# A change to a kernel

A Trainium2 kernel in raw Bass. Each change is traced through the code before it is run; then its result is given, and at the end why.

## The inputs

From the reference program:

~~~python
kernel_name = 'mk_xattn_ffn_d4_seqx_r8_fb5c23'
~~~

The reference program's inputs, by name, type and shape:

~~~text
x: float32 [128, 64, 128]
ctx_1024: float32 [128, 64, 128]
itok_SxS2_0_2016: int32 [64, 64]
mask_BxS2_ff1: float32 [128, 64]
mask_Bx1x1xS2_if1: int32 [128, 1, 1, 64]
L0_xattn_igate_w: float32 [8, 384]
L0_xattn_igate_b: float32 [8]
L0_xattn_fgate_w: float32 [8, 384]
L0_xattn_fgate_b: float32 [8]
L0_xattn_rpe: float32 [2017, 128]
L0_xattn_ln_w: float32 [128]
L0_xattn_ln_b: float32 [128]
L0_ffn_wf: float32 [128, 128]
L0_ffn_uf: float32 [128, 128]
L0_ffn_bf: float32 [128]
L0_ffn_wi: float32 [128, 128]
L0_ffn_ui: float32 [128, 128]
L0_ffn_bi: float32 [128]
L0_ffn_wc: float32 [128, 128]
L0_ffn_uc: float32 [128, 128]
L0_ffn_bc: float32 [128]
L0_ffn_wo: float32 [128, 128]
L0_ffn_uo: float32 [128, 128]
L0_ffn_bo: float32 [128]
L0_ffn_in_c: float32 [128]
L1_xattn_Wq: float32 [128, 16, 64]
L1_xattn_bq: float32 [16, 64]
L1_xattn_Wk: float32 [128, 16, 64]
L1_xattn_bk: float32 [16, 64]
L1_xattn_Wv: float32 [128, 16, 64]
L1_xattn_bv: float32 [16, 64]
L1_xattn_Wo: float32 [16, 64, 128]
L1_xattn_bo: float32 [128]
L1_ffn_Wr: float32 [8, 128]
L1_ffn_We: float32 [8, 128, 128]
L2_xattn_wq: float32 [128, 128]
L2_xattn_wk: float32 [128, 128]
L2_xattn_wv: float32 [128, 128]
L2_xattn_ln_gamma: float32 [128]
L2_xattn_ln_beta: float32 [128]
L2_xattn_dense_w: float32 [128, 128]
L2_xattn_dense_b: float32 [128]
L2_ffn_W_router: float32 [128, 4]
L2_ffn_W1: float32 [4, 128, 512]
L2_ffn_b1: float32 [4, 512]
L2_ffn_Wo: float32 [512, 128]
L2_ffn_bo: float32 [128]
L2_ffn_ln_gamma: float32 [128]
L2_ffn_ln_beta: float32 [128]
L3_xattn_Wq: float32 [128, 128]
L3_xattn_Wk: float32 [128, 128]
L3_xattn_Wv: float32 [128, 128]
L3_xattn_Wo: float32 [128, 128]
L3_ffn_gate_w: float32 [128, 8]
L3_ffn_fc_w: float32 [8, 128, 512]
L3_ffn_proj_w: float32 [8, 512, 128]
~~~

## The kernel

This version passes the check below. Parts that the changes do not touch are left out, as marked.

~~~python
from contextlib import ExitStack
import concourse.bass as bass
from concourse import mybir
F32 = mybir.dt.float32
BF16 = mybir.dt.bfloat16
I32 = mybir.dt.int32
ALU = mybir.AluOpType
ACT = mybir.ActivationFunctionType
AX_X = mybir.AxisListType.X
ds = bass.ds
P = 128
B, S, D = 128, 64, 128
TOK = B * S
NT = TOK // P
NG = NT // 4
GW = 4 * P
LN_EPS = 1e-5
H0, C0 = 8, 16
H1, C1 = 16, 64
HP1 = H1 // 2
# ... lines 21 to 25 left out
def tile_of(t, i):
    return t[:, ds(i, 1), :].rearrange("p a w -> p (a w)")
def tiles_of(t, i, n):
    return t[:, ds(i, n), :]
def skewed(eng, units, front, back):
    front(0, 0, 0)
    with eng.Fori(0, units // 2 - 1) as j:
        front(2 * j + 1, 1, j)
        back(2 * j, 0, j)
        front(2 * j + 2, 0, j + 1)
        back(2 * j + 1, 1, j)
    last = units // 2 - 1
    front(units - 1, 1, last)
    back(units - 2, 0, last)
    back(units - 1, 1, last)
def two_slots(eng, units, body):
    with eng.Fori(0, units // 2) as j:
        body(2 * j, 0, j)
        body(2 * j + 1, 1, j)
def pipelined(eng, units, steps):
    deepest = max(lag for lag, _ in steps)
    full = (deepest + 1) // 2 * 2
    def one_round(n, j=None):
        for lag, step in steps:
            if j is not None:
                step(2 * j + (n - lag), (n - lag) % 2, j + (n - lag) // 2)
            elif 0 <= n - lag < units:
                step(n - lag, (n - lag) % 2, (n - lag) // 2)
    for n in range(full):
        one_round(n)
    with eng.Fori(0, (units - full) // 2) as j:
# ... lines 57 to 62 stand in the diff
    with eng.Fori(0, units // 2 - 1) as j:
        second(2 * j, 0, j)
        first(2 * j + 1, 1, j)
        third(2 * j, 0, j)
        second(2 * j + 1, 1, j)
        first(2 * j + 2, 0, j + 1)
        third(2 * j + 1, 1, j)
    last = units // 2 - 1
    second(units - 2, 0, last)
    first(units - 1, 1, last)
    third(units - 2, 0, last)
    second(units - 1, 1, last)
    third(units - 1, 1, last)
class Chain:
    def __init__(self, eng, sem, base=0):
        self.eng, self.sem, self.base, self.n = eng, sem, base, 0
    def __call__(self, ins):
        self.n += 1
        ins.then_inc(self.sem, 1)
        self.eng.wait_ge(self.sem, self.base + self.n)
def free_at(u):
    return u + 1
def done_at(u, n=2):
    return u + 1 + n
def bcast_mid(ap, n):
    return ap.rearrange("p (a w) -> p a w", a=1).broadcast_to([ap.shape[0], n, ap.shape[1]])
def bcast_in(ap, n):
    return ap.rearrange("p (w a) -> p w a", a=1).broadcast_to([ap.shape[0], ap.shape[1], n])
class Stage:
# ... lines 92 to 101 left out
    def sb(self, name, shape, dt=F32):
        return self.ctx.enter_context(self.nc.sbuf_tensor(f"{self.name}_{name}", shape, dt))
    def ps(self, name, shape, dt=F32):
        return self.ctx.enter_context(self.nc.psum_tensor(f"{self.name}_{name}", shape, dt))
    def sem(self, name):
        self.sems.append(self.nc.alloc_semaphore(name=f"{self.name}_{name}"))
        return self.sems[-1]
class Resident:
    pass
def stage_setup(nc, R, A):
    with Stage(nc, "setup") as st:
        loaded, made, zeroed = st.sem("loaded"), st.sem("made"), st.sem("zeroed")
        with nc.Block() as block:
            @block.sync
            def _(sp):
                sp.dma_start(R.X[:], A["x"].rearrange("(i p) d -> p i d", p=P)).then_inc(loaded, 16)
                sp.wait_ge(loaded, 16)
            @block.vector
            def _(dve):
# ... lines 121 to 125 left out
                for h in range(2):
                    rows = slice(64 * h, 64 * h + 64)
                    for t in (R.same2, R.tri_incl, R.tri_strict):
                        dve.memset(t[rows, 64 * h:64 * h + 64], 1.0).then_inc(zeroed, 1)
                    dve.memset(R.vmask[rows, :, h, :], 1.0).then_inc(zeroed, 1)
# ... lines 131 to 133 left out
            def _(gp):
# ... lines 135 to 143 left out
                for h in range(2):
                    rows = slice(64 * h, 64 * h + 64)
# ... lines 146 to 159 left out
def stage_stats(nc, R, name, src=None, eps=LN_EPS):
    src = R.X if src is None else src
    with Stage(nc, name) as st:
        raw, t0, t1 = R.stats, R.t0, R.t1
        chain, rooted, var_ready = st.sem("chain"), st.sem("rooted"), st.sem("var_ready")
        with nc.Block() as block:
            @block.vector
            def _(dve):
                with dve.Fori(0, NG) as g:
                    for k in range(4):
                        i = g * 4 + k
                        dve.bn_stats(tile_of(raw, i), tile_of(src, i)).then_inc(chain, 1)
                dve.wait_ge(chain, NT)
                m0, v0, m1, v1 = (raw[:, :, c] for c in (1, 2, 4, 5))
                dve.tensor_tensor(R.mean[:], m0, m1, ALU.add).then_inc(chain, 1)
                dve.tensor_tensor(t0[:], m0, m1, ALU.subtract).then_inc(chain, 1)
                dve.tensor_tensor(t1[:], v0, v1, ALU.add).then_inc(chain, 1)
                dve.wait_ge(chain, NT + 3)
                dve.tensor_scalar(R.mean[:], R.mean[:], 0.5, None, ALU.mult).then_inc(chain, 1)
# ... lines 179 to 189 left out
def stage_norm_T(nc, R, name, w=None, E=0, logits=None, ctxT=None, w_ctx=(), bias=None):
    with Stage(nc, name) as st:
        xh = st.sb("xh", [P, 2, 4, P])
        ps = [st.ps(f"ps{k}", [P, GW]) for k in range(2)]
        normed, turned, moved = (st.sem(n) for n in ("normed", "turned", "moved"))
# ... lines 195 to 198 left out
            wload, prod, taken, ready = (st.sem(n) for n in ("wload", "prod", "taken", "ready"))
        if ctxT is not None:
# ... lines 201 to 203 left out
            cload = [st.sem(f"cload{k}") for k in range(2)]
        n_loads = 16 * (1 + (len(w_ctx) + 1 if ctxT is not None else 0))
        with nc.Block() as block:
            if w is not None:
                @block.sync
                def _(sp):
                    sp.dma_start(ws[:], w).then_inc(wload, 16)
                    if ctxT is not None:
# ... lines 212 to 214 left out
                        def body(g, s, j):
                            sp.wait_ge(prod, free_at(g))
                            sp.dma_start(cs[:, s, :], ctxT[:, ds(g * GW, GW)]).then_inc(cload[s], 16)
# ... lines 218 to 312 left out
def stage_hop(nc, R, A):
    NV = S // 2
# ... lines 315 to 317 left out
        rows = st.sb("rows", [P, NV, D])
# ... lines 319 to 325 left out
        rows_in, turned, spread, prod, moved = (st.sem(n) for n in ("rows_in", "turned", "spread", "prod", "moved"))
# ... lines 327 to 334 left out
                def body(r, s, j):
                    sp.wait_ge(moved, r * 4 + 4 + 4)
                    sp.dma_start(R.khop[:, ds(4 * r, 4), :], kh[:, s, :, :]).then_inc(stored[s], 16)
# ... lines 338 to 381 left out
                def body(r, s, j):
                    dve.wait_ge(prod, r * 4 + 4)
                    dve.tensor_copy(qv[:, s, :, :], q3[:, ds(4 * r, 4), :])
                    dve.wait_ge(turned, done_at(r))
                    for k in range(4):
                        sp = dve.tensor_tensor(bd[:, s, k, :, :], bcast_mid(rT[s][:, k * S:k * S + S], H0),
                                               bcast_in(R.bd16[:], S), ALU.mult)
                    sp.then_inc(spread, 1)
# ... lines 390 to 392 left out
        qT = st.sb("qT", [P, 2, P])
# ... lines 394 to 396 left out
        kbd = st.sb("kbd", [P, 2, 2, H0, S])
        vbd = st.sb("vbd", [P, 2, 2, D])
        dg = st.sb("dg", [P, 2, 512])
        arg = st.sb("arg", [P, 2, 512])
        dec = st.sb("dec", [P, 2, 512])
        cc = st.sb("cc", [P, 2, 512])
        cT = st.sb("cT", [P, 2, 512])
        psA = [st.ps(f"psA{k}", [P, 512]) for k in range(2)]
# ... lines 405 to 408 left out
        diag, bias_sum, scores, kspread, vspread, argd, decd, ccd, ct, ctm, hd, hm, mchain, cchain = (
            st.sem(n) for n in ("diag", "bias_sum", "scores", "kspread", "vspread", "argd", "decd", "ccd",
                                "ct", "ctm", "hd", "hm", "mchain", "cchain"))
        heads = lambda ap: ap.rearrange("p (h t) -> p h t", h=H0)
# ... lines 413 to 521 left out
def stage_headnorm(nc, R, A):
    N = NT * H0
    with Stage(nc, "headnorm") as st:
# ... lines 525 to 527 left out
        loaded, chain, ex, ready, rooted, squared, cent = (
            st.sem(n) for n in ("loaded", "chain", "ex", "ready", "rooted", "squared", "cent"))
        y = R.Y[:].rearrange("p i (h c) -> p (i h) c", c=C0)
        with nc.Block() as block:
# ... lines 532 to 536 left out
            def _(dve):
                link = Chain(dve, chain)
                rs, rm = (t[:].rearrange("p i h -> p (i h)") for t in (R.rowsum, R.rowmax))
# ... lines 540 to 563 left out
            def _(act):
                act.wait_ge(ready, 1)
                act.activation(en[:], t0[:], ACT.Exp, scale=-1.0).then_inc(ex, 1)
# ... lines 567 to 570 left out
def stage_scan(nc, R, A):
    NB = B // 8
    with Stage(nc, "scan") as st:
        wx = st.sb("wx", [P, 3, P])
        uc = st.sb("uc", [P, 3, P])
        bias = st.sb("bias", [P, 4])
# ... lines 577 to 580 left out
        ps = [[st.ps(f"ps{k}_{q}", [P, 512]) for q in range(3)] for k in range(2)]
        loaded, start, cstep, gact, part, xpart, hstep, freed, zero = (
            st.sem(n) for n in ("loaded", "start", "cstep", "gact", "part", "xpart", "hstep", "freed", "zero"))
        with nc.Block() as block:
            @block.sync
            def _(sp):
                sp.dma_start(wx[:], A["lstm_wT"].rearrange("n i m -> i n m")[:, 0:3, :]).then_inc(loaded, 16)
                sp.dma_start(uc[:], A["lstm_uT"].rearrange("n i m -> i n m")[:, 0:3, :]).then_inc(loaded, 16)
                with nc.allow_non_contiguous_dma("bias columns"):
                    sp.dma_start(bias[:], A["lstm_bT"]).then_inc(loaded, 16)
                    sp.dma_start(cin[:], A["in_c"].rearrange("(p a) -> p a", a=1)).then_inc(loaded, 16)
            @block.vector
            def _(dve):
                dve.memset(c[:], 0.0).then_inc(zero, 1)
                dve.wait_ge(loaded, 64)
                dve.wait_ge(zero, 1)
                dve.tensor_scalar(c[:, 0, :], c[:, 0, :], cin[:, 0:1], None, ALU.add).then_inc(cstep, 1)
                def body(t, s, j):
                    dve.wait_ge(gact, t * 3 + 1 + 48)
                    dve.wait_ge(cstep, t + 1)
                    dve.tensor_tensor(fc[:], gates[:, s, 0, :], c[:, s, :], ALU.mult).then_inc(part, 1)
                    dve.wait_ge(gact, t * 3 + 3 + 48)
                    dve.tensor_tensor(ig[:], gates[:, s, 1, :], gates[:, s, 2, :], ALU.mult).then_inc(part, 1)
                    dve.wait_ge(part, t * 2 + 2)
                    dve.tensor_tensor(c[:, 1 - s, :], fc[:], ig[:], ALU.add).then_inc(cstep, 1)
                two_slots(dve, B, body)
            @block.tensor
            def _(pe):
# ... lines 609 to 614 left out
                def steps(n, s, j):
                    for k in range(8):
                        t = n * 8 + k
                        pe.wait_ge(cstep, t + 1)
                        for q in range(3):
                            pe.matmul(ps[s][q][:, k * S:k * S + S], uc[:, q, :], c[:, k % 2, :], start=False,
                                      stop=True, skip_group_check=True).then_inc(hstep, 1)
                skewed(pe, NB, xparts, steps)
            @block.scalar
            def _(act):
                act.sem_inc(gact, 48)
                def steps(n, s, j):
                    for k in range(8):
                        t = n * 8 + k
                        for q, f in enumerate((ACT.Sigmoid, ACT.Sigmoid, ACT.Tanh)):
                            act.wait_ge(hstep, t * 3 + q + 1)
                            act.activation(gates[:, k % 2, q, :], ps[s][q][:, k * S:k * S + S], f,
                                           bias=bias[:, q:q + 1]).then_inc(gact, 1)
                two_slots(act, NB, steps)
        wo, uo = st.sb("wo", [P, P]), st.sb("uo", [P, P])
        hT = st.sb("hT", [P, 2, GW])
        cb = st.sb("cb", [P, S])
        ws = st.sem("ws")
        prod, tanhd, turned, added = (st.sem(n) for n in ("prod", "tanhd", "turned", "added"))
        with nc.Block() as block:
            @block.sync
            def _(sp):
                sp.dma_start(wo[:], A["lstm_wT"][3]).then_inc(ws, 16)
                sp.dma_start(uo[:], A["lstm_uT"][3]).then_inc(ws, 16)
            @block.tensor
            def _(pe):
# ... lines 646 to 648 left out
                def front(g, s, j):
                    pe.wait_ge(tanhd, free_at(g))
                    pe.matmul(ps[s][0][:], wo[:], R.XT[:, ds(g * GW, GW)], start=True, stop=False)
                    pe.matmul(ps[s][0][:].rearrange("p (b t) -> p b t", b=8), uo[:], bcast_mid(c[:, 0, :], 8),
                              start=False, stop=True).then_inc(prod, 1)
                def back(g, s, j):
                    pe.wait_ge(tanhd, done_at(g))
                    pe.wait_ge(added, free_at(g))
                    for k in range(4):
                        t = pe.transpose(ps[s][1][:, k * P:k * P + P], hT[:, s, k * P:k * P + P], R.ident[:])
                    t.then_inc(turned, 1)
                skewed(pe, NG, front, back)
            @block.scalar
            def _(act):
                act.sem_inc(tanhd, 2)
                def body(g, s, j):
                    act.wait_ge(prod, done_at(g))
                    act.wait_ge(turned, free_at(g))
                    act.activation(hT[:, s, :], ps[s][0][:], ACT.Tanh, bias=bias[:, 3:4]).then_inc(tanhd, 1)
                two_slots(act, NG, body)
            @block.vector
            def _(dve):
                dve.sem_inc(added, 2)
                def body(g, s, j):
                    dve.wait_ge(turned, done_at(g))
                    x = tiles_of(R.X, g * 4, 4)
                    dve.tensor_tensor(x, ps[s][1][:].rearrange("p (k d) -> p k d", k=4), x,
# ... lines 676 to 915 stand in the diff
        rev, eq, hot0, hot1, lg2 = (st.sb(n, [P, w]) for n, w in (
            ("rev", E), ("eq", N), ("hot0", N), ("hot1", N), ("lg2", N)))
        m0, m1, r, ex, w0, w1 = (st.sb(n, [P, NT]) for n in ("m0", "m1", "r", "ex", "w0", "w1"))
        ps = st.ps("ps", [P, 512])
        chain, ready, exd, revd, pos = (st.sem(n) for n in ("chain", "ready", "exd", "revd", "pos"))
        v = lambda t: t.rearrange("p (i e) -> p i e", e=E)
        with nc.Block() as block:
            @block.gpsimd
            def _(gp):
                gp.iota(rev[:].bitcast(I32), pattern=[[-1, E]], base=E, channel_multiplier=0).then_inc(revd, 1)
            @block.vector
            def _(dve):
                link = Chain(dve, chain)
                dve.wait_ge(revd, 1)
                link(dve.tensor_copy(rev[:], rev[:].bitcast(I32)))
                def first_largest(lg, m, hot):
                    link(dve.tensor_reduce(m[:], v(lg), AX_X, ALU.max))
                    link(dve.tensor_tensor(v(eq[:]), v(lg), bcast_in(m[:], E), ALU.is_equal))
                    link(dve.tensor_tensor(v(eq[:]), v(eq[:]), bcast_mid(rev[:], NT), ALU.mult))
                    link(dve.tensor_reduce(r[:], v(eq[:]), AX_X, ALU.max))
                    link(dve.tensor_tensor(v(hot), v(eq[:]), bcast_in(r[:], E), ALU.is_equal))
                first_largest(R.lg[:, 0:N], m0, hot0[:] if two else R.wt[:, 0:N])
                if two:
# ... lines 939 to 941 left out
                    dve.tensor_tensor(m1[:], m1[:], m0[:], ALU.subtract).then_inc(ready, 1)
                    dve.wait_ge(exd, 1)
                    link(dve.tensor_scalar(w0[:], ex[:], 1.0, None, ALU.add))
                    link(dve.reciprocal(w1[:], w0[:]))
# ... lines 946 to 948 left out
                    link(dve.tensor_tensor(v(hot0[:]), v(hot0[:]), bcast_in(w1[:], E), ALU.mult))
                    link(dve.tensor_tensor(v(hot1[:]), v(hot1[:]), bcast_in(w0[:], E), ALU.mult))
# ... lines 951 to 955 left out
            if two:
                @block.scalar
                def _(act):
                    act.wait_ge(ready, 1)
                    act.activation(ex[:], m1[:], ACT.Exp).then_inc(exd, 1)
# ... lines 961 to 965 left out
def stage_experts1(nc, R, A):
    with Stage(nc, "experts1") as st:
# ... lines 968 to 970 left out
        ps = [[st.ps(f"ps{k}_{h}", [P, 512]) for h in range(2)] for k in range(2)]
        wload, xload = st.sem("wload"), [st.sem("xload0"), st.sem("xload1")]
        prod, used, chain = st.sem("prod"), st.sem("used"), st.sem("chain")
        with nc.Block() as block:
            @block.sync
            def _(sp):
                sp.dma_start(we[:].rearrange("p (e f) -> p e f", e=E1), A["f1_we"].rearrange("e d f -> d e f")
                             ).then_inc(wload, 16)
                def body(i, s, j):
                    sp.wait_ge(prod, free_at(i))
                    sp.dma_start(xs[:, s, :], R.XT[:, ds(i * P, P)]).then_inc(xload[s], 16)
                two_slots(sp, NT, body)
            @block.tensor
            def _(pe):
                pe.sem_inc(prod, 2)
                pe.wait_ge(wload, 16)
                def body(i, s, j):
                    pe.wait_ge(xload[s], j * 16 + 16)
                    pe.wait_ge(used, i + 1)
                    for h in range(2):
                        m = pe.matmul(ps[s][h][:], xs[:, s, :], we[:, h * 512:h * 512 + 512], start=True, stop=True)
                    m.then_inc(prod, 1)
                two_slots(pe, NT, body)
            @block.vector
            def _(dve):
                dve.sem_inc(used, 2)
                dve.sem_inc(chain, 2)
                def body(i, s, j):
                    dve.wait_ge(prod, done_at(i))
                    for e in range(E1):
                        dve.wait_ge(chain, i * 9 + max(e + 1, 2))
                        prev = tile_of(R.X, i) if e == 0 else acc[:, e % 2, :]
                        src = ps[s][e // 4][:, (e % 4) * D:(e % 4) * D + D]
                        w = R.wt[:, ds(i * E1 + e, 1)]
                        if e == 1:
                            m = dve.tensor_scalar(acc[:, 1, :], src, w, None, ALU.mult)
                        else:
                            m = dve.scalar_tensor_tensor(out=acc[:, e % 2, :], in0=src, scalar=w, in1=prev,
                                                         op0=ALU.mult, op1=ALU.add)
                        m.then_inc(chain, 1)
                    dve.wait_ge(chain, i * 9 + E1 + 2)
                    dve.sem_inc(used, 1)
                    dve.tensor_tensor(tile_of(R.X, i), acc[:, 0, :], acc[:, 1, :], ALU.add).then_inc(chain, 1)
                two_slots(dve, NT, body)
def stage_project2(nc, R, A, qkv, mean, rstd, nbias):
    N = 3 * NT
    with Stage(nc, "project2") as st:
        w3 = st.sb("w3", [P, 3, D])
        cT, xh, xT = (st.sb(n, [P, 2, GW]) for n in ("cT", "xh", "xT"))
# ... lines 1020 to 1023 left out
        wload, cload = st.sem("wload"), [st.sem("cload0"), st.sem("cload1")]
        normed, turned, xtm, prod, copied, statd, var_ready, rooted, chain = (
            st.sem(n) for n in ("normed", "turned", "xtm", "prod", "copied", "statd", "var_ready", "rooted", "chain"))
        with nc.Block() as block:
            @block.sync
            def _(sp):
                for n, a in enumerate((A["l2_wq"], A["l2_wk"], A["l2_wv"])):
                    sp.dma_start(w3[:, n, :], a).then_inc(wload, 16)
                def body(g, s, j):
                    sp.wait_ge(prod, g * 4 + 1)
                    sp.dma_start(cT[:, s, :], A["ctxT"][:, ds(g * GW, GW)]).then_inc(cload[s], 16)
# ... lines 1035 to 1117 left out
        qT = st.sb("qT", [P, 2, P])
# ... lines 1119 to 1121 left out
        psK = st.ps("psK", [P, 2, 512])
        psT, psA, psO = ([st.ps(f"{n}{k}", [P, 512]) for k in range(2)] for n in ("psT", "psA", "psO"))
# ... lines 1124 to 1138 left out
                def norm(i, s, j):
                    act.wait_ge(featd, free_at(i))
                    for n in range(3):
                        m = act.activation(n3[:, s, n, :], qkv[:, ds(i, 1), n * D:n * D + D].rearrange(
                            "p a d -> p (a d)"), ACT.Identity, bias=nbias[:, ds(i * 3 + n, 1)],
                            scale=rstd[:, ds(i * 3 + n, 1)])
                    m.then_inc(n3d, 1)
# ... lines 1146 to 1236 left out
def stage_experts2(nc, R, A):
    NC = I2 // P
# ... lines 1239 to 1241 left out
        wo = st.sb("wo", [P, NC, D])
        bo = st.sb("bo", [1, D])
        xh = st.sb("xh", [P, 2, 4, D])
# ... lines 1245 to 1249 left out
        psT, psH, psY = ([st.ps(f"{n}{k}", [P, 512]) for k in range(2)] for n in ("psT", "psH", "psY"))
        psB = st.ps("psB", [P, 512])
        wload = st.sem("wload")
        normed, masked, turned, tmoved, hot, hotm, hid, act_d, yd, added = (
            st.sem(n) for n in ("normed", "masked", "turned", "tmoved", "hot", "hotm", "hid", "act_d", "yd", "added"))
# ... lines 1255 to 1382 left out
        wq, wkv, wo = st.sb("wq", [P, D]), st.sb("wkv", [P, 2 * D]), st.sb("wo", [P, D])
        mask = st.sb("mask", [P, D])
        cT = st.sb("cT", [P, 2, GW])
        qT = st.sb("qT", [P, 2, GW])
# ... lines 1387 to 1390 left out
        psK = [st.ps(f"psK{k}", [P, 512]) for k in range(2)]
        psM = [st.ps(f"psM{k}", [P, 512]) for k in range(2)]
        psG = [st.ps(f"psG{k}", [P, 512]) for k in range(2)]
        psY = st.ps("psY", [P, 512])
        wload, cload = st.sem("wload"), [st.sem("cload0"), st.sem("cload1")]
        qd, qm, kd, km, md, mm, gd, gmv, yd, added, ready = (
            st.sem(n) for n in ("qd", "qm", "kd", "km", "md", "mm", "gd", "gmv", "yd", "added", "ready"))
# ... lines 1398 to 1404 left out
                def body(g, s, j):
                    sp.wait_ge(kd, 2 * g + 2)
                    sp.dma_start(cT[:, s, :], A["ctxT"][:, ds(g * GW, GW)]).then_inc(cload[s], 16)
# ... lines 1408 to 1506 left out
def stage_experts3(nc, R, A):
    NC = I3 // P
# ... lines 1509 to 1513 left out
        psY = [st.ps(f"psY{k}", [P, 512]) for k in range(2)]
        wload, hid, gelud, yd, used = (st.sem(n) for n in ("wload", "hid", "gelud", "yd", "used"))
# ... lines 1516 to 1529 left out
                def project(g, e):
                    pe.wait_ge(gelud, (g * E3 + e) * NC + NC + 4)
                    pe.wait_ge(used, (g * E3 + e) * 4 + 4)
                    for k in range(4):
                        for c in range(NC):
                            m = pe.matmul(psY[e % 2][:, k * P:k * P + P], hT[:, e % 2, c, k * P:k * P + P],
                                          proj[:, e, c, :], start=(c == 0), stop=(c == NC - 1))
                    m.then_inc(yd, 1)
# ... lines 1538 to 1570 left out
def program(nc, A, out, stop=None, start=0):
    ctx = ExitStack()
    with ctx:
        def sb(name, shape, dt=F32):
            return ctx.enter_context(nc.sbuf_tensor(name, shape, dt))
        R = Resident()
        R.X = sb("X", [P, NT, D])
        R.ident, R.same2, R.tri_incl, R.tri_strict = (
            sb(n, [P, P]) for n in ("ident", "same2", "tri_incl", "tri_strict"))
        R.ident_bf, R.causal = sb("ident_bf", [P, P], BF16), sb("causal", [P, 512], BF16)
        R.delta, R.ones = sb("delta", [P, S]), sb("ones", [P, 512])
        R.bd16, R.bd16q = sb("bd16", [P, H0]), sb("bd16q", [P, H0])
        R.bd8 = sb("bd8", [P, H2, C2])
        R.vmask = sb("vmask", [P, 4, 2, C0])
        R.vmask128 = R.vmask[:].rearrange("p a b c -> p (a b c)")
        R.stats, R.t0, R.t1 = sb("stats", [P, NT, 6]), sb("t0", [P, NT]), sb("t1", [P, NT])
        R.mean, R.rstd = sb("mean", [P, NT]), sb("rstd", [P, NT])
        R.cs, R.g = sb("cs", [P, NT * H0]), sb("g", [P, NT, H0])
        R.rowmax, R.rowsum = sb("rowmax", [P, NT, H0]), sb("rowsum", [P, NT, H0])
        R.khop = nc.dram_tensor("khop", (B, S, H0 * S), F32, kind="Internal").ap()
# ... lines 1591 to 1618 left out
        R.lg, R.wt = sb("lg", [P, 512]), sb("wt", [P, 512])
# ... lines 1620 to 1643 left out
        R.XT = sb("XT5", [P, TOK])
# ... lines 1645 to 1696 left out
    A = {
        name: nc.dram_tensor(f"in_{name}", a.shape, mybir.dt.from_np(a.dtype), kind="ExternalInput").ap()
        for name, a in arrays.items()}
# ... lines 1700 to 1709 left out
~~~

## The check

Each version is built for the chip and then run in the instruction-level simulator with its race detector on. The run must end, and the outputs must be finite and agree with the reference within bounds. A version can fail by a data race, a semaphore race, a deadlock, NaN or inf, wrong values, a read of memory that it has not written, or a refusal by the build. The simulator fills memory that was never written with NaN and refuses most reads of bytes that still belong to an earlier tile. The race detector takes semaphore waits and drains, with what follows from them, as order. Queue order serves between TensorE's matmuls and transposes, except in the row-tile case below; on another engine it does not order a compute instruction's write after an earlier compute instruction's read, whatever the distance. It also counts as data races, when nothing orders them, two engines on one PSUM bank and 32-partition quadrant, reads included; two matmuls from different row tiles of one tiling mode into one bank and quadrant; and two Pool instructions in which different Q7 cores both read or both write the same 16 partitions, the cores being counted from each operand's start partition. A wait on an engine's compute instruction covers its earlier compute instructions. Most reads of SBUF or PSUM bytes last written under another tensor's name are refused, padding included.

## Change 1, to the kernel above

~~~diff
--- before.py
+++ after.py
@@ -57,6 +57,23 @@
         one_round(full, j)
         one_round(full + 1, j)
     for n in range(units, units + deepest):
+        one_round(n)
+def octets(eng, total, steps):
+    lags = [lag for lag, _ in steps]
+    before = (max(lags) + 7) // 8 * 8
+    def one_round(n, j=None):
+        for lag, step in steps:
+            c = n - lag
+            if j is not None:
+                step(8 * j + c, c, j)
+            elif 0 <= c < total:
+                step(c, c, 0)
+    for n in range(min(lags), before):
+        one_round(n)
+    with eng.Fori(0, (total - 8 - before) // 8) as j:
+        for k in range(8):
+            one_round(before + k, j)
+    for n in range(total - 8, total + max(lags)):
         one_round(n)
 def three_steps(eng, units, first, second, third):
     first(0, 0, 0)
@@ -676,240 +693,247 @@
                                       ALU.add).then_inc(added, 1)
                 two_slots(dve, NG, body)
 def stage_attend(nc, R, A):
-    NH = 8
+    NU, UW = NT // 2, 2 * P
+    NKQ = 9
+    AHEAD, KQ_AHEAD, V_AHEAD = 6, 15, 9
     with Stage(nc, "attend") as st:
         wq, wk, wv = (st.sb(n, [P, H1 * C1]) for n in ("wq", "wk", "wv"))
         wo = st.sb("wo", [P, HP1, D])
         bq, bk, bv = (st.sb(n, [P, HP1]) for n in ("bq", "bk", "bv"))
         bo, row = st.sb("bo", [1, D]), st.sb("row", [1, D])
-        xh = st.sb("xh", [P, 2, 4, P])
-        xT = st.sb("xT", [P, GW])
-        cT = st.sb("cT", [P, 2, GW])
-        c2 = st.sb("c2", [P, 8, 2, S])
-        qT = st.sb("qT", [P, HP1, GW])
-        kbd = st.sb("kbd", [P, HP1, 8, 2, S])
-        vbd = st.sb("vbd", [P, 8, HP1, 2, C1])
-        top = st.sb("top", [P, 2, 8])
-        tot, rs = st.sb("tot", [P, 2, 8]), st.sb("rs", [P, 2, 8])
+        xh, xT = st.sb("xh", [P, 2, P]), st.sb("xT", [P, UW])
+        cT = st.sb("cT", [P, 2, UW])
+        c2 = st.sb("c2", [P, 2, 4, 2, S])
+        qT = st.sb("qT", [P, 2, HP1, UW])
+        kbd = st.sb("kbd", [P, 2, HP1, 4, 2, S])
+        vbd = st.sb("vbd", [P, 2, 4, HP1, 2, C1])
+        top, tot, rs = st.sb("top", [P, 2, 8]), st.sb("tot", [P, 4, 8]), st.sb("rs", [P, 4, 8])
         arg, pr, pT, o, oT = (st.sb(n, [P, 2, 512]) for n in ("arg", "pr", "pT", "o", "oT"))
-        psA = [st.ps(f"psA{k}", [P, 512]) for k in range(2)]
         psS = [st.ps(f"psS{k}", [P, 512]) for k in range(2)]
-        psP, psO, psV, psY = (st.ps(n, [P, 512]) for n in ("psP", "psO", "psV", "psY"))
-        wload, cload = st.sem("wload"), [st.sem("cload0"), st.sem("cload1")]
-        values_in = st.sem("values_in")
-        normed, a_full, a_free, zero, rowd, rowm, biasd, group_s, group_v = (
-            st.sem(n) for n in ("normed", "a_full", "a_free", "zero", "rowd", "rowm", "biasd", "group_s", "group_v"))
-        s_done, argd, expd, sumd, ptd, ptm, pvd, od, otd, otm, yd, added, chain = (
-            st.sem(n) for n in ("s_done", "argd", "expd", "sumd", "ptd", "ptm", "pvd", "od", "otd", "otm",
-                                "yd", "added", "chain"))
-        NA = 1 + 8 + 8 + 16
+        psK, psB, psP, psO, psV, psY = (st.ps(n, [P, 512]) for n in ("psK", "psB", "psP", "psO", "psV", "psY"))
+        wload, cload, c2load = st.sem("wload"), *([st.sem(f"{n}{k}") for k in range(2)] for n in ("cload", "c2load"))
+        (normed, kq_full, kq_free, v_full, v_free, zero, rowd, rowm, biasd) = (
+            st.sem(n) for n in ("normed", "kq_full", "kq_free", "v_full", "v_free", "zero", "rowd", "rowm", "biasd"))
+        (s_done, topd, argd, expd, totd, sumd, ptd, ptm, pvd, od, otd, otm, yd, added) = (
+            st.sem(n) for n in ("s_done", "topd", "argd", "expd", "totd", "sumd", "ptd", "ptm", "pvd", "od", "otd",
+                                "otm", "yd", "added"))
         heads = lambda ap: ap.rearrange("p (h t) -> p h t", h=8)
+        lo, hi = slice(0, 64), slice(64, P)
+        unit = lambda c, j: 2 * j + c // 4
+        slot = lambda c: c // 4 % 2
+        place = lambda c: (slot(c), c % 4 // 2, c % 2)
+        before = lambda i: i + 2
+        kq_taken = lambda u, n: u * NKQ + n + 1 + KQ_AHEAD
         with nc.Block() as block:
             @block.sync
             def _(sp):
                 for w, a in ((wq, A["a1_wq"]), (wk, A["a1_wk"]), (wv, A["a1_wv"]), (wo, A["a1_wo"]), (bq, A["a1_bqT"]),
                              (bk, A["a1_bkT"]), (bv, A["a1_bvT"]), (bo, A["a1_bo"])):
                     sp.dma_start(w[:], a).then_inc(wload, 16)
-                def body(g, s, j):
-                    sp.wait_ge(group_s, free_at(g))
-                    src = A["ctxT"][:, ds(g * GW, GW)]
-                    sp.dma_start(cT[:, s, :], src).then_inc(cload[s], 16)
-                    sp.wait_ge(values_in, g + 1)
+                def load_c(u, s, j):
+                    sp.wait_ge(kq_free, kq_taken(u - 2, 3))
+                    sp.dma_start(cT[:, s, :], A["ctxT"][:, ds(u * UW, UW)]).then_inc(cload[s], 16)
+                def load_c2(u, s, j):
+                    sp.wait_ge(v_free, u * 8 - 8 + V_AHEAD)
                     for h in range(2):
-                        sp.dma_start(c2[:, :, h, :], src.rearrange("p (b t) -> p b t", b=8)).then_inc(cload[s], 16)
-                two_slots(sp, NG, body)
+                        sp.dma_start(c2[:, s, :, h, :], A["ctxT"][:, ds(u * UW, UW)].rearrange(
+                            "p (b t) -> p b t", b=4)).then_inc(c2load[s], 16)
+                pipelined(sp, NU, ((1, load_c2), (0, load_c)))
             @block.gpsimd
             def _(gp):
                 gp.memset(kbd[:], 0.0).then_inc(zero, 1)
                 gp.memset(vbd[:], 0.0).then_inc(zero, 1)
             @block.tensor
             def _(pe):
-                pe.sem_inc(values_in, 1)
-                for q in (s_done, group_s):
-                    pe.sem_inc(q, 2)
-                for q in (ptd, pvd, otd, yd):
+                for q in (s_done, pvd):
+                    pe.sem_inc(q, AHEAD)
+                for q in (ptd, otd, yd):
                     pe.sem_inc(q, 2)
                 pe.wait_ge(wload, 128)
                 for h in range(HP1):
                     m = pe.matmul(psY[0:1, 0:D], bv[:, h:h + 1], wo[:, h, :], start=(h == 0), stop=(h == HP1 - 1))
                 m.then_inc(rowd, 1)
                 pe.wait_ge(rowm, 1)
-                def body(g, s, j):
-                    na = [0]
-                    def bank():
-                        pe.wait_ge(a_free, g * NA + na[0] + 1)
-                        na[0] += 1
-                        return psA[(s + na[0] - 1) % 2]
-                    pe.wait_ge(normed, g + 1)
-                    b = bank()
-                    for k in range(4):
-                        t = pe.transpose(b[:, k * P:k * P + P], xh[:, s, k, :], R.ident[:])
-                    t.then_inc(a_full, 1)
-                    pe.wait_ge(cload[s], j * 48 + 48)
-                    for h in range(HP1):
-                        b = bank()
-                        pe.matmul(b[:], wk[:, h * P:h * P + P], cT[:, s, :], start=True, stop=True).then_inc(a_full, 1)
-                    pe.wait_ge(a_free, g * NA + 1 + 2)
-                    for h in range(HP1):
-                        b = bank()
-                        pe.matmul(b[:], wq[:, h * P:h * P + P], xT[:], start=True, stop=True).then_inc(a_full, 1)
-                    for n in range(8):
-                        for h in range(2):
-                            b = bank()
-                            pe.matmul(b[:], c2[:, n, :, :].rearrange("p a t -> p (a t)"), wv[:, h * 512:h * 512 + 512], start=True,
-                                      stop=True).then_inc(a_full, 1)
-                    pe.wait_ge(a_free, g * NA + NA + 2)
-                    pe.sem_inc(values_in, 1)
-                    def scores(n):
-                        pe.wait_ge(argd, g * NH + n + 1)
-                        for b in range(2):
-                            for k in range(4):
-                                h, nb = (n % 2) * 4 + k, (n // 2) * 2 + b
-                                m = pe.matmul(psS[n % 2][64 * b:64 * b + 64, k * P:k * P + P],
-                                              qT[:, h, nb * S:nb * S + S],
-                                              kbd[:, h, nb, :, :].rearrange("p a t -> p (a t)"),
-                                              start=True, stop=True)
-                        m.then_inc(s_done, 1)
-                    def turn_p(n):
-                        pe.wait_ge(expd, g * NH + n + 1 + 2)
-                        pe.wait_ge(ptm, g * NH + n + 1)
+                def project_kq(part):
+                    def step(i, c, j):
+                        u, s, m = unit(c, j), slot(c), c % 4
+                        n = 2 * (m % 2) + part
+                        if part == 2:
+                            if m != 1:
+                                return
+                            pe.wait_ge(normed, u + 1)
+                            pe.wait_ge(kq_free, kq_taken(u, 3))
+                            for k in range(2):
+                                t = pe.transpose(psK[:, k * P:k * P + P], xh[:, k, :], R.ident[:])
+                            t.then_inc(kq_full, 1)
+                            return
+                        w, x = (wk, cT[:, s, :]) if m < 2 else (wq, xT[:])
+                        if m == 0 and part == 0:
+                            pe.wait_ge(cload[s], (2 * j + c // 4 - s) * 8 + 16)
+                        pe.wait_ge(kq_free, kq_taken(u, (n if m < 2 else n + 5) - 1))
+                        for a in range(2):
+                            h = 2 * n + a
+                            p = pe.matmul(psK[:, a * UW:a * UW + UW], w[:, h * P:h * P + P], x, start=True, stop=True)
+                        p.then_inc(kq_full, 1)
+                    return step
+                def project_v(h):
+                    def step(i, c, j):
+                        s, b = slot(c), c % 4
+                        if b == 0 and h == 0:
+                            pe.wait_ge(c2load[s], (2 * j + c // 4 - s) * 16 + 32)
+                        pe.wait_ge(v_free, i * 2 + h + V_AHEAD)
+                        pe.matmul(psB[:], c2[:, s, b, :, :].rearrange("p a t -> p (a t)"),
+                                  wv[:, h * 512:h * 512 + 512], start=True, stop=True).then_inc(v_full, 1)
+                    return step
+                def scores(i, c, j):
+                    s, t, half = place(c)
+                    pe.wait_ge(kq_free, kq_taken(unit(c, j), NKQ - 1))
+                    pe.wait_ge(argd, free_at(i))
+                    for b in range(2):
                         for k in range(4):
-                            t = pe.transpose(psP[:, k * P:k * P + P], pr[:, n % 2, k * P:k * P + P], R.ident[:])
-                        t.then_inc(ptd, 1)
-                    def values(n):
-                        pe.wait_ge(ptm, g * NH + n + 1 + 1)
-                        pe.wait_ge(od, g * NH + n + 2)
-                        for b in range(2):
-                            for k in range(4):
-                                h, nb = (n % 2) * 4 + k, (n // 2) * 2 + b
-                                m = pe.matmul(psV[64 * b:64 * b + 64, k * P:k * P + P],
-                                              pT[:, n % 2, k * P + 64 * b:k * P + 64 * b + 64],
-                                              vbd[:, nb, h, :, :].rearrange("p a t -> p (a t)"),
-                                              start=True, stop=True)
-                        m.then_inc(pvd, 1)
-                    def turn_o(n):
-                        pe.wait_ge(od, g * NH + n + 3)
-                        pe.wait_ge(otm, g * NH + n + 1)
+                            h, nb = half * 4 + k, t * 2 + b
+                            m = pe.matmul(psS[c % 2][64 * b:64 * b + 64, k * P:k * P + P], qT[:, s, h, nb * S:nb * S + S],
+                                          kbd[:, s, h, nb, :, :].rearrange("p a t -> p (a t)"), start=True, stop=True)
+                    m.then_inc(s_done, 1)
+                def turn_p(i, c, j):
+                    pe.wait_ge(expd, done_at(i))
+                    pe.wait_ge(ptm, before(i))
+                    for k in range(4):
+                        t = pe.transpose(psP[:, k * P:k * P + P], pr[:, c % 2, k * P:k * P + P], R.ident[:])
+                    t.then_inc(ptd, 1)
+                def values(i, c, j):
+                    s, t, half = place(c)
+                    pe.wait_ge(ptm, done_at(i))
+                    pe.wait_ge(od, before(i))
+                    pe.wait_ge(v_free, (i + 2 * t + 1 - c % 4) * 2 + 2 + V_AHEAD)
+                    for b in range(2):
                         for k in range(4):
-                            t = pe.transpose(psO[:, k * P:k * P + P], o[:, n % 2, k * P:k * P + P], R.ident[:])
-                        t.then_inc(otd, 1)
-                    def project(n):
-                        pe.wait_ge(otm, g * NH + n + 1 + 1)
-                        if n % 2 == 0:
-                            pe.wait_ge(added, g * 4 + n // 2 + 1)
-                            pe.matmul(psY[:, 0:D], R.ones[0:1, 0:P], row[:], start=True, stop=False)
-                        for k in range(4):
-                            m = pe.matmul(psY[:, 0:D], oT[:, n % 2, k * P:k * P + P], wo[:, (n % 2) * 4 + k, :],
-                                          start=False, stop=(n % 2 == 1 and k == 3))
-                        m.then_inc(yd, 1)
-                    for n in range(NH + 4):
-                        for lag, step in enumerate((scores, turn_p, values, turn_o, project)):
-                            if 0 <= n - lag < NH:
-                                step(n - lag)
-                    pe.wait_ge(yd, g * NH + NH + 2)
-                    pe.sem_inc(group_s, 1)
-                two_slots(pe, NG, body)
+                            h, nb = half * 4 + k, t * 2 + b
+                            m = pe.matmul(psV[64 * b:64 * b + 64, k * P:k * P + P],
+                                          pT[:, c % 2, k * P + 64 * b:k * P + 64 * b + 64],
+                                          vbd[:, s, nb, h, :, :].rearrange("p a t -> p (a t)"), start=True, stop=True)
+                    m.then_inc(pvd, 1)
+                def turn_o(i, c, j):
+                    pe.wait_ge(od, done_at(i))
+                    pe.wait_ge(otm, before(i))
+                    for k in range(4):
+                        t = pe.transpose(psO[:, k * P:k * P + P], o[:, c % 2, k * P:k * P + P], R.ident[:])
+                    t.then_inc(otd, 1)
+                def project(i, c, j):
+                    pe.wait_ge(otm, done_at(i))
+                    if c % 2 == 0:
+                        pe.wait_ge(added, 4 * j + c // 2 + 1)
+                        pe.matmul(psY[:, 0:D], R.ones[0:1, 0:P], row[:], start=True, stop=False)
+                    for k in range(4):
+                        m = pe.matmul(psY[:, 0:D], oT[:, c % 2, k * P:k * P + P], wo[:, (c % 2) * 4 + k, :],
+                                      start=False, stop=(c % 2 == 1 and k == 3))
+                    m.then_inc(yd, 1)
+                octets(pe, 2 * NT, ((5, values), (-4, project_kq(0)), (3, turn_p), (1, project_v(0)), (7, turn_o),
+                                    (-4, project_kq(1)), (9, project), (1, project_v(1)), (0, scores),
+                                    (-4, project_kq(2))))
             @block.scalar
             def _(act):
-                act.sem_inc(a_free, 2)
-                act.sem_inc(expd, 2)
-                act.sem_inc(ptm, 1)
-                act.sem_inc(otm, 1)
+                for q in (expd, ptm, otm):
+                    act.sem_inc(q, 2)
+                act.sem_inc(kq_free, KQ_AHEAD)
+                act.sem_inc(v_free, V_AHEAD)
                 act.wait_ge(rowd, 1)
                 act.wait_ge(zero, 2)
                 act.wait_ge(biasd, 1)
-                def body(g, s, j):
-                    na = [0]
-                    def moved(src, dsts, **kw):
-                        act.wait_ge(a_full, g * NA + na[0] + 1)
-                        for dst, rows in dsts:
-                            f = ACT.Identity if kw else ACT.Copy
-                            bias = {"bias": kw["bias"][rows, :]} if kw else {}
-                            if kw.get("scale"):
-                                bias["scale"] = kw["scale"]
-                            m = act.activation(dst, src(psA[(s + na[0]) % 2][rows, :]), f, **bias)
-                        m.then_inc(a_free, 1)
-                        na[0] += 1
-                    allr, lo, hi = slice(0, P), slice(0, 64), slice(64, P)
-                    same = lambda ap: ap
-                    moved(same, [(xT[:], allr)])
-                    toks = lambda ap: ap.rearrange("p (b t) -> p b t", b=8)
-                    for h in range(HP1):
-                        moved(toks, [(kbd[lo, h, :, 0, :], lo), (kbd[hi, h, :, 1, :], hi)], bias=bk[:, h:h + 1])
-                    for h in range(HP1):
-                        moved(same, [(qT[:, h, :], allr)], bias=bq[:, h:h + 1], scale=C1 ** -0.5)
-                    for n in range(8):
-                        for h in range(2):
-                            act.wait_ge(a_full, g * NA + na[0] + 1)
-                            src = psA[(s + na[0]) % 2][:].rearrange("p (k a d) -> p k a d", k=4, a=2)
-                            act.activation(vbd[lo, n, 4 * h:4 * h + 4, 0, :], src[lo, :, 0, :], ACT.Copy)
-                            act.activation(vbd[hi, n, 4 * h:4 * h + 4, 1, :], src[hi, :, 1, :],
-                                           ACT.Copy).then_inc(a_free, 1)
-                            na[0] += 1
-                    def exps(n):
-                        act.wait_ge(argd, g * NH + n + 1 + 2)
-                        act.wait_ge(ptd, g * NH + n + 1)
-                        act.wait_ge(sumd, g * NH + n + 1)
-                        act.activation(pr[:, n % 2, :], arg[:, n % 2, :], ACT.Exp).then_inc(expd, 1)
-                    def move_p(n):
-                        act.wait_ge(ptd, g * NH + n + 1 + 2)
-                        act.wait_ge(pvd, g * NH + n + 1)
-                        act.activation(pT[:, n % 2, :], psP[:], ACT.Copy).then_inc(ptm, 1)
-                    def move_o(n):
-                        act.wait_ge(otd, g * NH + n + 1 + 2)
-                        act.wait_ge(yd, g * NH + n + 1)
-                        act.activation(oT[:, n % 2, :], psO[:], ACT.Copy).then_inc(otm, 1)
-                    for n in range(NH + 3):
-                        for lag, step in enumerate((exps, move_p, None, move_o)):
-                            if step and 0 <= n - lag < NH:
-                                step(n - lag)
-                two_slots(act, NG, body)
+                def move_kq(part):
+                    def step(i, c, j):
+                        u, s, m = unit(c, j), slot(c), c % 4
+                        n = 2 * (m % 2) + part
+                        if part == 2:
+                            if m == 1:
+                                act.wait_ge(kq_full, u * NKQ + 4 + 1)
+                                act.activation(xT[:], psK[:, 0:UW], ACT.Copy).then_inc(kq_free, 1)
+                            return
+                        act.wait_ge(kq_full, u * NKQ + (n if m < 2 else n + 5) + 1)
+                        if n == 0:
+                            act.wait_ge(s_done, u * 4 - 5 + 1 + AHEAD)
+                        for a in range(2):
+                            h, src = 2 * n + a, psK[:, a * UW:a * UW + UW]
+                            if m < 2:
+                                src = src.rearrange("p (b t) -> p b t", b=4)
+                                act.activation(kbd[lo, s, h, :, 0, :], src[lo, :, :], ACT.Identity, bias=bk[lo, h:h + 1])
+                                p = act.activation(kbd[hi, s, h, :, 1, :], src[hi, :, :], ACT.Identity,
+                                                   bias=bk[hi, h:h + 1])
+                            else:
+                                p = act.activation(qT[:, s, h, :], src, ACT.Identity, bias=bq[:, h:h + 1],
+                                                   scale=C1 ** -0.5)
+                        p.then_inc(kq_free, 1)
+                    return step
+                def move_v(h):
+                    def step(i, c, j):
+                        s, b = slot(c), c % 4
+                        act.wait_ge(v_full, i * 2 + h + 1)
+                        act.wait_ge(pvd, unit(c, j) * 4 - 5 + 1 + AHEAD)
+                        src = psB[:].rearrange("p (k a d) -> p k a d", k=4, a=2)
+                        act.activation(vbd[lo, s, b, 4 * h:4 * h + 4, 0, :], src[lo, :, 0, :], ACT.Copy)
+                        act.activation(vbd[hi, s, b, 4 * h:4 * h + 4, 1, :], src[hi, :, 1, :],
+                                       ACT.Copy).then_inc(v_free, 1)
+                    return step
+                def exps(i, c, j):
+                    act.wait_ge(argd, done_at(i))
+                    act.wait_ge(ptd, free_at(i))
+                    act.wait_ge(totd, free_at(i))
+                    act.activation(pr[:, c % 2, :], arg[:, c % 2, :], ACT.Exp).then_inc(expd, 1)
+                def move_p(i, c, j):
+                    act.wait_ge(ptd, done_at(i))
+                    act.wait_ge(pvd, i - 2 + 1 + AHEAD)
+                    act.activation(pT[:, c % 2, :], psP[:], ACT.Copy).then_inc(ptm, 1)
+                def move_o(i, c, j):
+                    act.wait_ge(otd, done_at(i))
+                    act.wait_ge(yd, free_at(i))
+                    act.activation(oT[:, c % 2, :], psO[:], ACT.Copy).then_inc(otm, 1)
+                octets(act, 2 * NT, ((4, move_p), (2, exps), (-4, move_kq(0)), (8, move_o), (1, move_v(0)),
+                                     (-4, move_kq(1)), (1, move_v(1)), (-4, move_kq(2))))
             @block.vector
             def _(dve):
-                dve.sem_inc(argd, 2)
-                dve.sem_inc(sumd, 2)
-                dve.sem_inc(od, 2)
+                for q in (argd, totd, od):
+                    dve.sem_inc(q, 2)
+                dve.sem_inc(sumd, 4)
                 dve.sem_inc(added, 1)
                 dve.wait_ge(rowd, 1)
                 dve.tensor_tensor(row[:], psY[0:1, 0:D], bo[:], ALU.add).then_inc(rowm, 1)
                 dve.tensor_scalar(bq[:], bq[:], C1 ** -0.5, None, ALU.mult).then_inc(biasd, 1)
-                def norm(g, s, j):
-                    dve.wait_ge(group_s, free_at(g))
-                    for k in range(4):
-                        i = g * 4 + k
-                        m = dve.tensor_scalar(xh[:, s, k, :], tile_of(R.X, i), R.mean[:, ds(i, 1)],
-                                              R.rstd[:, ds(i, 1)], ALU.subtract, ALU.mult)
+                def norm(i, c, j):
+                    if c % 4:
+                        return
+                    u = unit(c, j)
+                    dve.wait_ge(kq_free, kq_taken(u - 1, 4))
+                    for k in range(2):
+                        t = u * 2 + k
+                        m = dve.tensor_scalar(xh[:, k, :], tile_of(R.X, t), R.mean[:, ds(t, 1)],
+                                              R.rstd[:, ds(t, 1)], ALU.subtract, ALU.mult)
                     m.then_inc(normed, 1)
-                def body(g, s, j):
-                    link = Chain(dve, chain, g * NH * 2)
-                    def soft(n):
-                        dve.wait_ge(s_done, g * NH + n + 1 + 2)
-                        dve.wait_ge(argd, g * NH + n + 1)
-                        link(dve.tensor_reduce(top[:, n % 2, :], heads(psS[n % 2][:]), AX_X, ALU.max))
-                        dve.wait_ge(expd, g * NH + n + 1)
-                        dve.tensor_tensor(heads(arg[:, n % 2, :]), heads(psS[n % 2][:]),
-                                          bcast_in(top[:, n % 2, :], S), ALU.subtract).then_inc(argd, 1)
-                    def sums(n):
-                        dve.wait_ge(expd, g * NH + n + 1 + 2)
-                        dve.wait_ge(od, g * NH + n + 1)
-                        link(dve.tensor_reduce(tot[:, n % 2, :], heads(pr[:, n % 2, :]), AX_X, ALU.add))
-                        dve.reciprocal(rs[:, n % 2, :], tot[:, n % 2, :]).then_inc(sumd, 1)
-                    def scale(n):
-                        dve.wait_ge(pvd, g * NH + n + 1 + 2)
-                        dve.wait_ge(sumd, g * NH + n + 1 + 2)
-                        dve.wait_ge(otd, g * NH + n + 1)
-                        dve.tensor_tensor(heads(o[:, n % 2, :]), heads(psV[:]), bcast_in(rs[:, n % 2, :], C1),
-                                          ALU.mult).then_inc(od, 1)
-                    def add(n):
-                        if n % 2:
-                            i = g * 4 + n // 2
-                            dve.wait_ge(yd, g * NH + n + 1 + 2)
-                            dve.tensor_tensor(tile_of(R.X, i), psY[:, 0:D], tile_of(R.X, i), ALU.add).then_inc(added, 1)
-                    for n in range(NH + 4):
-                        for lag, step in enumerate((soft, sums, scale, None, add)):
-                            if step and 0 <= n - lag < NH:
-                                step(n - lag)
-                skewed(dve, NG, norm, body)
+                def soft(i, c, j):
+                    dve.wait_ge(s_done, i + 1 + AHEAD)
+                    dve.wait_ge(argd, before(i))
+                    dve.tensor_reduce(top[:, c % 2, :], heads(psS[c % 2][:]), AX_X, ALU.max).then_inc(topd, 1)
+                    dve.wait_ge(topd, i + 1)
+                    dve.wait_ge(expd, free_at(i))
+                    dve.tensor_tensor(heads(arg[:, c % 2, :]), heads(psS[c % 2][:]),
+                                      bcast_in(top[:, c % 2, :], S), ALU.subtract).then_inc(argd, 1)
+                def sums(i, c, j):
+                    dve.wait_ge(expd, done_at(i))
+                    dve.wait_ge(sumd, i + 1)
+                    dve.tensor_reduce(tot[:, c % 4, :], heads(pr[:, c % 2, :]), AX_X, ALU.add).then_inc(totd, 1)
+                    dve.wait_ge(totd, done_at(i))
+                    dve.reciprocal(rs[:, c % 4, :], tot[:, c % 4, :]).then_inc(sumd, 1)
+                def scale(i, c, j):
+                    dve.wait_ge(pvd, i + 1 + AHEAD)
+                    dve.wait_ge(sumd, i + 1 + 4)
+                    dve.wait_ge(otd, free_at(i))
+                    dve.tensor_tensor(heads(o[:, c % 2, :]), heads(psV[:]), bcast_in(rs[:, c % 4, :], C1),
+                                      ALU.mult).then_inc(od, 1)
+                def add(i, c, j):
+                    if c % 2:
+                        t = 4 * j + c // 2
+                        dve.wait_ge(yd, done_at(i))
+                        dve.tensor_tensor(tile_of(R.X, t), psY[:, 0:D], tile_of(R.X, t), ALU.add).then_inc(added, 1)
+                octets(dve, 2 * NT, ((6, scale), (10, add), (3, sums), (1, soft), (-4, norm)))
 def stage_route(nc, R, name, E, two, capacity):
     N = NT * E
     with Stage(nc, name) as st:
~~~

### Trace

Step 1. The diff in order.
- Hunk 1 closes `pipelined` with its own `one_round(n)` and adds `octets`, an eight-round loop with per-step lags.
- Hunk 2 rewrites `stage_attend` from groups of four tiles to units of two. `xh`, `xT` and `cT` shrink; `c2`, `qT`, `kbd` and `vbd` get two unit slots; `tot` and `rs` get four slots.
- PSUM: `psA` goes; `psK` and `psB` come.
- Semaphores: `a_full`, `a_free`, `values_in`, `group_s`, `group_v`, `chain` go; `kq_*`, `v_*`, `c2load`, `topd`, `totd` come.
- The sync, PE, ACT and DVE bodies are all new; gpsimd is kept.

Step 2. Does `octets` cover each index once? `total` is 128. For PE the lags run from -4 to 9, so `before` is 16: rounds -4..15 unrolled, 13 trips for 16..119, then 120..136. In the loop c runs from 7 (n=16, lag 9) up, and the largest index is 119+4=123. The last `project` is 136-9=127. ACT has `before` 8 and 14 trips, with lag 8 at n=8 giving c=0. DVE has `before` 16 and lag 10 ending at 137-10=127. `unit` is 2j+c//4, which equals i//4, and `slot` is its parity because 2j is even. The coverage is exact.

Step 3. Space. PSUM is two `psS` banks plus six others, 8 of 8. SBUF: `qT`, `kbd`, `vbd`, `c2` keep their bytes; `xh` drops from 4096 to 1024 bytes, `xT` and `cT` halve; `tot` and `rs` grow by 64 each. The total falls.

Step 4. The sync loads. `load_c(u)` waits `kq_taken(u - 2, 3)`: 1 for u=0, 10 for u=1, both under the initial 15, and 19 for u=2, which is unit 0's four key moves. Those moves waited on `kq_full`, so the matmuls reading `cT` are finished. `load_c2(u)` waits 8u+1: 1, 9, then 17 = 9+8, all of unit 0. PE's `cload` wait is 8(u-s)+16 and its `c2load` wait 8·2(u-s)+32, full counts of 16 and 32 per use. The Trainium skill's DMA page warns that only a full count means landed data and that in-flight DMAs sharing a semaphore can mislead. Here the slot's next load is issued only after its old one was consumed, so the warning is met.

Step 5. `psK`, nine uses per unit: keys 0..3, transpose 4, queries 5..8. PE waits for index-1: index 0 of unit 0 asks for 15, which is the initial value; index 5 asks for index 4, so `xT` is written. ACT waits `kq_full` for its own index. Two matmuls of 256 columns fill 512, one bank. Both start a group; the skill's PSUM page says this clears bits rather than data, and neither accumulates later. `xT` is overwritten after `kq_full` ≥ 9u+5, past queries of unit u-1. `xh` is rewritten after `kq_taken(u - 1, 4)`, 11 for u=0.

Step 6. Slots of `kbd` and `qT`. Unit u overwrites unit u-2, last read by scores 4u-5. ACT waits `u * 4 - 5 + 1 + AHEAD` = 4u+2, and `s_done` after scores 4u-5 is exactly 4u-4+6. For u=0 and 1 it asks 2 and 6 of 6. `vbd` uses the same figure on `pvd`. The off-diagonal zeros come from gpsimd and ACT waits `zero` at 2.

Step 7. `psB` and the values. PE asks `i * 2 + h + 9`, every earlier move. `values` at c%4=2 (t=1) asks through batch i+1, since i+2+1-2 = i+1; at c%4=1 through batch i. Both batches it reads are covered.

Step 8. The per-step buffers; an initial 2 makes `free_at` mean step i-2, `before` i-1, `done_at` i.
- `psS[c % 2]`: `argd` of i-2, after both DVE reads.
- `arg`: `expd` of i-2. `top`: `argd` of i-1, own `topd`.
- `pr`: `ptd` and `totd` of i-2, both readers.
- `psP`: `ptm` of i-1. `pT`: `pvd` ≥ i+5, values(i-2).
- `psV`: `od` of i-1. `o`: `otd` of i-2. `psO`: `otm` of i-1. `oT`: `yd` of i-2.
- `psY`: even projects wait `added` ≥ t+1, tile t-1 added. `row` is guarded by `rowm`.

Step 9. Does anything order the write of `rs[:, c % 4, :]` by the reciprocal of i after the read by scale(i-4)? Both are DVE, whose queue does not order write after read. `sums` waits `expd`, `sumd` and `totd`, and none is raised by scale itself; but `totd` is raised by the reduction of i, a compute instruction that DVE issues after scale(i-4), so the wait for it before the reciprocal covers that read. Via `expd`, the chain reaches turn_p(i-2) and values(i-4), which asked only for scale(i-5), one short. However, in round i+3 DVE runs scale(i-3) before sums(i). It waits `pvd` for values(i-3), and that PE step waited `od` ≥ `before(i-3)`, scale(i-4). So the order exists by this chain too. For i below 4 there is no earlier reader; in the tail scale(i-3) is still present. `tot` needs reciprocal(i-4): `sumd` ≥ i+1 with 4 initial gives it.

Step 10. `R.X`: norm reads tiles 2u and 2u+1, and add later writes them on the same engine. The add waits `yd`, incremented by PE after PE waited `normed` ≥ u+1, whose increment is on the last of two reads. Ordered.

Step 11. Deadlock? In round n, PE needs from ACT's round n: move_p(n-4) before turn_p, move_o(n-8) before turn_o, kq0 before kq1, move_v0 before v1, kq1 before kq2. ACT's list is move_p, exps, kq0, move_o, v0, kq1, v1, kq2; PE issues kq0, v0, kq1, v1, kq2 ahead of each need. ACT's move_p, exps and move_o need only round n-1. PE needs DVE's scale(n-6) and add(n-10) of round n, which need PE round n-1. scores(n) needs soft(n-2), round n-1, and unit keys moved by round n-1. Transposes for u at round 4u-3 need norm from round 4u-4. load_c(u+1), wanted at round 4u, queues behind load_c2(u), which needs values moved in ACT round 4u-4. Every edge points back, so no cycle.

Step 12. Operands and values. Each DVE instruction has one PSUM input; gpsimd touches SBUF only. `kbd[lo, s, h, :, 0, :]` is [64,4,64], matching the source split b=4. `heads` is 8×64. The query scale and pre-scaled bias agree. Each semaphore has one incrementing engine, or the sync queue, with initial increments ahead.

Step 13. Forecast: no fault was found. The reciprocal's write to the four-slot `rs` is closed by `dve.wait_ge(totd, done_at(i))` right before it, and also by scale(i-3)'s `dve.wait_ge(pvd, i + 1 + AHEAD)` together with `pe.wait_ge(od, before(i))`. The remaining doubt is the builder's handling of the many register wait values, which the printed lines do not show. A pass is expected.

Verdict before the run: it passes the check (chance of passing: 88 in 100).

### Result

The version passed the check.

## Why change 1 passed

A near version failed with a data race:

~~~text
RaceCondition: Single-core race (core 0)
WRITE(attend_cT) without proper synchronization with prior op READ(attend_cT) which is PE instruction #1921, but this WRITE is only synchronized with PE instructions through #1919. The current op is SDMA packets on HWDGE queue of SP (qSPDynamicHW) engines 0,1,2,3,4,5,6,7,8,9,10,11,12,13,14,15 (#380 on engine 0).
Prior Instruction I-3365 :  PE Matmult out=[dt.float32@attend_psK_set+256:[[512, 128], [1, 256]]] in=[dt.float32@attend_cT_set:[[512, 128], [1, 256]], dt.float32@attend_wk_set+896:[[1024, 128], [1, 128]]] start_tensor_calc=True stop_tensor_calc=True tile_size=(128, 128) tile_position=(0, 0)  update:S[attend_kq_full]++1
[cut]
~~~

From that version to this one (the hunks that bear on the fault; 6 others are left out):

~~~diff
--- before.py
+++ after.py
@@ -725,4 +724,5 @@
         place = lambda c: (slot(c), c % 4 // 2, c % 2)
         before = lambda i: i + 2
+        kq_taken = lambda u, n: u * NKQ + n + 1 + KQ_AHEAD
         with nc.Block() as block:
             @block.sync
@@ -732,8 +732,8 @@
                     sp.dma_start(w[:], a).then_inc(wload, 16)
                 def load_c(u, s, j):
-                    sp.wait_ge(k_used, free_at(u))
+                    sp.wait_ge(kq_free, kq_taken(u - 2, 3))
                     sp.dma_start(cT[:, s, :], A["ctxT"][:, ds(u * UW, UW)]).then_inc(cload[s], 16)
                 def load_c2(u, s, j):
-                    sp.wait_ge(v_used, free_at(u))
+                    sp.wait_ge(v_free, u * 8 - 8 + V_AHEAD)
                     for h in range(2):
                         sp.dma_start(c2[:, s, :, h, :], A["ctxT"][:, ds(u * UW, UW)].rearrange(
@@ -748,8 +748,6 @@
                 for q in (s_done, pvd):
                     pe.sem_inc(q, AHEAD)
-                for q in (ptd, otd, yd, k_used, v_used):
+                for q in (ptd, otd, yd):
                     pe.sem_inc(q, 2)
-                for q in (t_done, q_used):
-                    pe.sem_inc(q, 1)
                 pe.wait_ge(wload, 128)
                 for h in range(HP1):
@@ -765,20 +763,17 @@
                                 return
                             pe.wait_ge(normed, u + 1)
-                            pe.wait_ge(kq_free, u * NKQ + 4 + 1)
+                            pe.wait_ge(kq_free, kq_taken(u, 3))
                             for k in range(2):
                                 t = pe.transpose(psK[:, k * P:k * P + P], xh[:, k, :], R.ident[:])
                             t.then_inc(kq_full, 1)
-                            pe.sem_inc(t_done, 1)
                             return
                         w, x = (wk, cT[:, s, :]) if m < 2 else (wq, xT[:])
                         if m == 0 and part == 0:
                             pe.wait_ge(cload[s], (2 * j + c // 4 - s) * 8 + 16)
-                        pe.wait_ge(kq_free, u * NKQ + (n if m < 2 else n + 5) + 1)
+                        pe.wait_ge(kq_free, kq_taken(u, (n if m < 2 else n + 5) - 1))
                         for a in range(2):
                             h = 2 * n + a
                             p = pe.matmul(psK[:, a * UW:a * UW + UW], w[:, h * P:h * P + P], x, start=True, stop=True)
                         p.then_inc(kq_full, 1)
-                        if n == 3:
-                            pe.sem_inc(k_used if m < 2 else q_used, 1)
                     return step
                 def project_v(h):
@@ -843,6 +836,6 @@
                 for q in (expd, ptm, otm):
                     act.sem_inc(q, 2)
-                for q in (kq_free, v_free):
-                    act.sem_inc(q, 1)
+                act.sem_inc(kq_free, KQ_AHEAD)
+                act.sem_inc(v_free, V_AHEAD)
                 act.wait_ge(rowd, 1)
                 act.wait_ge(zero, 2)
~~~

The riskiest place is reuse of input slots across engines, above all `cT`: a DMA overwrites a slot that key matmuls of two units earlier read. `load_c` waits `kq_taken(u - 2, 3)`, 19 for u=2, which is the initial 15 plus four moves. ACT makes each move only after `kq_full`, and that increment rides on the matmul itself (`p.then_inc(kq_full, 1)`). The wait therefore implies that the last key matmul has finished.

The near version waited on `k_used`, raised by a separate `pe.sem_inc` after that matmul. Its run reports a WRITE of `attend_cT` synchronized with PE only through #1919, while the READ is PE #1921. The named matmul reads `attend_wk_set+896`, so h=7 (n=3, a=1), the very one that `pe.sem_inc(k_used ...)` trails.

The deciding rule is on the skill's PSUM page: a sequencer-only increment waits for earlier instructions to be dispatched, not completed, so the increment belongs on the producing instruction. The message agrees.

`t_done` and `q_used` were raised the same way and are gone too, as is `v_used`, of which only the initial increment and the wait are printed: `c2` and `xh` reuse now waits on ACT moves, and `xT` reuse on `kq_full` alone. A failure from those three was not run.

On a chip. No chip run of this version is shown, and a pass in the simulator leaves that open.

The trace in hindsight. The forecast was right. Step 4 decided it: 19 for u=2 means unit 0's four key moves, each after `kq_full`, so the `cT` reads are finished; the near run failed on exactly that buffer. Step 5 closes `xh` and `xT` in the same way, and step 4 itself closes `c2`. Step 9's order for `rs` recounts correctly: scale(i-3) precedes sums(i) in round i+3 and reaches scale(i-4) through values(i-3).

One step has false words. Step 12: "Each DVE instruction has one PSUM input" should read at most one; `norm`, the `tot` reduction and the reciprocal have none.

The pass settles the doubt about the builder's register wait values. No step rested on left-out lines.

To carry over. When a buffer's reuse is signalled to another engine or a DMA, check that the increment is attached to the last reading instruction, to a later compute instruction of its engine, or to a consumer that waited for it, and not to a separate `sem_inc` issued after it with neither a wait covering it nor a drain between.
